# A change to a kernel

A Trainium2 kernel in raw Bass. Each change is traced through the code before it is run; then its result is given, and at the end why.

## The inputs

From the reference program:

~~~python
kernel_name = 'mk_dlrm_tower_d1_rec_r8_9a555a'
~~~

The reference program's inputs, by name, type and shape:

~~~text
r_dense_x: float32 [512, 128]
ids: int32 [512, 26]
tbl_0: float32 [125000, 128]
tbl_1: float32 [1000, 128]
tbl_2: float32 [12500, 128]
tbl_3: float32 [12500, 128]
tbl_4: float32 [1250, 128]
tbl_5: float32 [1000, 128]
tbl_6: float32 [1250, 128]
tbl_7: float32 [12500, 128]
tbl_8: float32 [1000, 128]
tbl_9: float32 [1000, 128]
tbl_10: float32 [1000, 128]
tbl_11: float32 [1250, 128]
tbl_12: float32 [1000, 128]
tbl_13: float32 [1000, 128]
tbl_14: float32 [1000, 128]
tbl_15: float32 [12500, 128]
tbl_16: float32 [1000, 128]
tbl_17: float32 [12500, 128]
tbl_18: float32 [1250, 128]
tbl_19: float32 [1000, 128]
tbl_20: float32 [1250, 128]
tbl_21: float32 [12500, 128]
tbl_22: float32 [12500, 128]
tbl_23: float32 [1250, 128]
tbl_24: float32 [1250, 128]
tbl_25: float32 [1000, 128]
W_top1: float32 [479, 512]
b_top1: float32 [512]
W_top2: float32 [512, 256]
b_top2: float32 [256]
W_top3: float32 [256, 1]
~~~

## The kernel

This version passes the check below.

~~~python
from contextlib import ExitStack
import concourse.bass as bass
from concourse import mybir
P = 128
B = 512
D = 128
NTAB = 26
F = NTAB + 1
DENSE = NTAB
PAIRS = F * (F - 1) // 2
N1, N2 = 512, 256
TILES = B // P
S = 32
SLOTS = P // S
BANK = 512
HALF = S // 2
C1, C2 = N1 // P, N2 // P
LOOKUP = [1, 5, 8, 9, 10, 12, 13, 14, 16, 19, 25]
NL = len(LOOKUP)
VOC = 1000
VC = 8
VK = VOC // VC
VM = VK // 16 * 16
VD = 3
ACHUNKS = [2] * NL
ABEFORE = [sum(ACHUNKS[:_k]) for _k in range(NL + 1)]
AWAY = 2
RAW = 3
WARM = 12
ROWB = 3
GATHER = [f for f in range(NTAB) if f not in LOOKUP]
NGA = len(GATHER)
GROUPS = [GATHER[_n:_n + 4] for _n in range(0, NGA, 4)]
NG = len(GROUPS)
ORDER = GATHER + LOOKUP + [DENSE]
SLOT_OF = {f: n for n, f in enumerate(ORDER)}
GROUPS_AFTER = {1: [0], 2: [1], 3: [2], 4: [3], 5: [4], 6: [5], 7: [6], 8: [7], 10: [8]}
FI = F - 1
GSIZE = [3, 3, 3, 3, 3, 3, 4, 4]
GFROM = [sum(GSIZE[:_g]) for _g in range(len(GSIZE))]
GPITCH = [_a + _m for _a, _m in zip(GFROM, GSIZE)]
GAT = [sum(_m * _p for _m, _p in zip(GSIZE[:_g], GPITCH)) for _g in range(len(GSIZE) + 1)]
ZC = 3
ZK = GAT[-1] // ZC
assert ZK * ZC == GAT[-1] and ZK <= P and sum(GSIZE) == FI
AHALF = 5
JHALF = GFROM[AHALF]
def pair_rows():
    row = {(a, b): a * (2 * F - a - 1) // 2 + b - a - 1 for a in range(F) for b in range(a + 1, F)}
    out = [None] * (ZC * P)
    for g, size in enumerate(GSIZE):
        for m in range(size):
            j = GFROM[g] + m + 1
            for i in range(j):
                c, n = divmod(GAT[g] + m * GPITCH[g] + i, ZK)
                out[c * P + n] = row[tuple(sorted((ORDER[i], ORDER[j])))]
    return out
def build(nc, denseT_in, ids, ids_lookup, tables, W1, W2, small, y):
    fp32 = mybir.dt.float32
    fp32r = mybir.dt.float32r
    u32 = mybir.dt.uint32
    i32 = mybir.dt.int32
    i16 = mybir.dt.int16
    ALU = mybir.AluOpType
    ACT = mybir.ActivationFunctionType
    with ExitStack() as ctx:
        def sb(name, shape, dt=fp32):
            return ctx.enter_context(nc.sbuf_tensor(name, shape, dt))
        def ps(name, shape):
            return ctx.enter_context(nc.psum_tensor(name, shape, fp32))
        def sem(name):
            return ctx.enter_context(nc.semaphore(name))
        ids_sb = sb("ids_sb", [P, TILES, NTAB], i32)
        ids_bc = sb("ids_bc", [P, NL, B], i16)
        rows = sb("rows", [P, ROWB, NGA, D])
        ident = sb("ident", [P, P])
        ident_r = sb("ident_r", [P, P], fp32r)
        vnr_i = sb("vnr_i", [P, VC], i32)
        vnr = sb("vnr", [P, VC])
        table_raw = sb("table_raw", [VK, RAW, VC, D])
        table_hi = sb("table_hi", [VK, 2, VC, D], fp32r)
        table_lo = sb("table_lo", [VK, 2, VC, D], fp32r)
        onehot = sb("onehot", [VK, 2, VC, B], fp32r)
        away = sb("away", [VK, 2, AWAY, B])
        featT = sb("featT", [P, TILES, F, P])
        denseT = sb("denseT", [P, TILES, P])
        gramT = sb("gramT", [P, FI, S])
        z = sb("z", [P, 2, GAT[-1]])
        zT = sb("zT", [P, ZC, 2, P])
        w1 = sb("w1", [P, ZC + 1, N1])
        w2 = sb("w2", [P, C1, N2])
        consts = sb("consts", [P, C1 + C2 + C2])
        h1T = sb("h1T", [P, 2, C1, P])
        h2T = sb("h2T", [P, 2, C2, P])
        y_row = sb("y_row", [1, P, TILES])
        b1c, b2c, w3 = consts[:, 0:C1], consts[:, C1:C1 + C2], consts[:, C1 + C2:]
        ps_tp = [ps(f"ps_tp{i}", [P, 4, P]) for i in range(2)]
        ps_gram = ps("ps_gram", [P, 2, BANK])
        ps_z = ps("ps_z", [P, BANK // P, P])
        ps_h1 = [ps(f"ps_h1{i}", [P, TILES, P]) for i in range(2)]
        ps_h2_bank = ps("ps_h2", [P, BANK // P, P])
        vnr_ps = ps_h1[1][0:VK, 0, 0:VC]
        last_z = [ps_tp[0][:, 0, :], ps_z[:, 1, :], ps_gram[:, 0, 0:P]]
        ps_h2 = [ps_h2_bank] * (TILES - 1) + [ps_tp[1]]
        table_bank = [ps_gram[:, k % 2, :] for k in range(NL)]
        ids_in = sem("ids_in")
        bc_in = [sem(f"bc_in_{i}") for i in range(3)]
        dense_in = sem("dense_in")
        dense_used = sem("dense_used")
        w1_in = sem("w1_in")
        w2_in = sem("w2_in")
        small_in = sem("small_in")
        raw_in = [sem(f"raw_in_{i}") for i in range(RAW)]
        ident_zero = sem("ident_zero")
        ident_ready = sem("ident_ready")
        ident_r_ready = sem("ident_r_ready")
        vnr_ready = sem("vnr_ready")
        vnr_copied = sem("vnr_copied")
        rows_in = [[sem(f"rows_in_{t}_{g}") for g in range(len(GROUPS))] for t in range(TILES)]
        hi_done = sem("hi_done")
        lo_done = sem("lo_done")
        onehot_dve = sem("onehot_dve")
        away_done = sem("away_done")
        warm_done = sem("warm_done")
        onehot_act = sem("onehot_act")
        table_done = sem("table_done")
        table_used = sem("table_used")
        group_done = sem("group_done")
        group_used = sem("group_used")
        gram_done = sem("gram_done")
        gramT_done = sem("gramT_done")
        z_done = sem("z_done")
        z_act = sem("z_act")
        ztp_done = sem("ztp_done")
        zT_done = sem("zT_done")
        ztp_last = sem("ztp_last")
        zT_act = sem("zT_act")
        zT_dve = sem("zT_dve")
        h1_done = sem("h1_done")
        h1_relu = sem("h1_relu")
        h2_done = sem("h2_done")
        h2_relu = sem("h2_relu")
        y_done = sem("y_done")
        y_copied = sem("y_copied")
        y_out = sem("y_out")
        def square(g):
            return gramT[:, GFROM[g]:GFROM[g] + GSIZE[g], 0:GPITCH[g]]
        def packed(t, g):
            return z[:, t % 2, GAT[g]:GAT[g + 1]].rearrange("p (j i) -> p j i", i=GPITCH[g])
        def bc_ready(k):
            return bc_in[min(k, 2)], 16
        block = ctx.enter_context(nc.Block())
        @block.sync
        def _(sp):
            def load_table(k):
                src = tables[LOOKUP[k]].rearrange("(k c) d -> k c d", c=VC)
                if k >= RAW:
                    sp.wait_ge(hi_done, k - RAW + 1)
                    sp.wait_ge(lo_done, k - RAW + 1)
                sp.dma_start(table_raw[0:VM, k % RAW], src[0:VM]).then_inc(raw_in[k % RAW], 16)
                sp.dma_start(table_raw[VM:VK, k % RAW], src[VM:VK]).then_inc(raw_in[k % RAW], 16)
            def spread_ids(a, b, sem):
                sp.dma_start(ids_bc[:, a:b, :].rearrange("p k b -> p (k b)"),
                             ids_lookup[:, a * B:b * B].broadcast_to([P, (b - a) * B])).then_inc(sem, 16)
            def load_w1(c):
                sp.dma_start(w1[:, c, :], W1[:, c, :]).then_inc(w1_in, 16)
            def load_w2(c):
                sp.dma_start(w2[:, 2 * c:2 * c + 2, :], W2[:, 2 * c:2 * c + 2, :]).then_inc(w2_in, 16)
            sp.dma_start(ids_sb[:, :, :], ids.rearrange("(p t) f -> p t f", t=TILES)).then_inc(ids_in, 16)
            spread_ids(0, 1, bc_in[0])
            load_table(0)
            spread_ids(1, 2, bc_in[1])
            load_table(1)
            spread_ids(2, NL, bc_in[2])
            load_table(2)
            sp.dma_start(denseT[:, :, :], denseT_in.rearrange("d (t p) -> d t p", p=P)).then_inc(dense_in, 16)
            for c in range(ZC + 1):
                load_table(RAW + c)
                load_w1(c)
            for c in range(C1 // 2):
                load_table(RAW + ZC + 1 + c)
                load_w2(c)
            sp.dma_start(consts[:, :], small).then_inc(small_in, 16)
            for k in range(RAW + ZC + 1 + C1 // 2, NL):
                load_table(k)
            sp.wait_ge(y_copied, TILES)
            sp.dma_start(y.rearrange("(a b) o -> a (b o)", a=1), y_row[:, :, :].rearrange("a p t -> a (p t)")
                         ).then_inc(y_out, 16)
            sp.wait_ge(y_out, 16)
        @block.gpsimd
        def _(pool):
            nc.gpsimd.memset(ident[:, :], 0.0).then_inc(ident_zero, 1)
            nc.gpsimd.iota(vnr_i[:, :], pattern=[[1, VC]], base=0, channel_multiplier=VC).then_inc(vnr_ready, 1)
            pool.wait_ge(ident_zero, 1)
            nc.gpsimd.affine_select(out=ident[:, :], in_=ident[:, :], compare_op=ALU.not_equal, fill=1.0,
                                    base=0, pattern=[[-1, P]], channel_multiplier=1).then_inc(ident_ready, 1)
            pool.wait_ge(ids_in, 16)
            for t in range(TILES):
                if t >= ROWB:
                    pool.wait_ge(group_done, NG * (t - ROWB + 1))
                for n, f in enumerate(GATHER):
                    nc.gpsimd.indirect_dma_start(
                        out=rows[:, t % ROWB, n, :], out_offset=None, in_=tables[f],
                        in_offset=bass.IndirectOffsetOnAxis(ap=ids_sb[:, t, f:f + 1].bitcast(u32), axis=0),
                    ).then_inc(rows_in[t][n // 4], 16)
        @block.tensor
        def _(pe):
            def keep_busy(count, bank=ps_z):
                for _ in range(count):
                    nc.tensor.matmul(bank[:, 0:ZC, :], ident_r[:, :],
                                     ident_r[:, :].rearrange("k (o p) -> k o p", o=1).broadcast_to([P, ZC, P]),
                                     start=True, stop=True)
            def lookup(k):
                if k >= 2:
                    pe.wait_ge(table_used, k - 1)
                pe.wait_ge(hi_done, k + 1)
                for n in range(2 * VC):
                    part, c = (n // VC, n % VC) if k == 0 else (n % 2, n // 2)
                    if c in (0, VD) and part == 0:
                        pe.wait_ge(onehot_dve, 2 * k + c // VD + 1)
                    if c >= VC - ACHUNKS[k] and part == 0:
                        pe.wait_ge(onehot_act, ABEFORE[k + 1] - VC + c + 1)
                    if n == (VC if k == 0 else 1):
                        pe.wait_ge(lo_done, k + 1)
                    last = nc.tensor.matmul(table_bank[k][:, :], (table_hi, table_lo)[part][:, k % 2, c, :],
                                            onehot[:, k % 2, c, :], start=n == 0, stop=n == 2 * VC - 1)
                last.then_inc(table_done, 1)
            def transpose_group(n):
                t, g = n // NG, n % NG
                if n >= 2:
                    pe.wait_ge(group_used, n - 1)
                pe.wait_ge(rows_in[t][g], 16 * len(GROUPS[g]))
                for k in range(len(GROUPS[g])):
                    last = nc.tensor.transpose(ps_tp[n % 2][:, k, :], rows[:, t % ROWB, 4 * g + k, :], ident[:, :])
                last.then_inc(group_done, 1)
            def gram(t, bank):
                if bank == 0:
                    pe.wait_ge(group_used, NG * (t + 1))
                    pe.wait_ge(table_used, NL)
                    pe.wait_ge(dense_used, 1)
                    if t >= 1:
                        pe.wait_ge(gramT_done, t)
                for k in range(HALF):
                    for s in range(SLOTS):
                        p = s * S + bank * HALF + k
                        last = nc.tensor.matmul(ps_gram[s * S:s * S + FI, bank, k * FI:(k + 1) * FI], featT[:, t, 0:FI, p],
                                                featT[:, t, 1:F, p], start=True, stop=True, tile_position=(0, s * S))
                last.then_inc(gram_done, 1)
            def transpose_z(t):
                pe.wait_ge(z_done, t + 1)
                if t >= 1:
                    pe.wait_ge(zT_done, t)
                for c in range(ZC):
                    last = nc.tensor.transpose(ps_z[0:ZK, c, :], z[:, t % 2, c * ZK:(c + 1) * ZK], ident[:, :])
                last.then_inc(ztp_done, 1)
            def transpose_last_z(c):
                t = TILES - 1
                if c == 0:
                    pe.wait_ge(z_act, AHALF)
                else:
                    pe.wait_ge(z_done, t + c)
                if c == 1:
                    pe.wait_ge(zT_done, t)
                nc.tensor.transpose(last_z[c][0:ZK], z[:, t % 2, c * ZK:(c + 1) * ZK], ident[:, :]).then_inc(ztp_last, 1)
            def layer1_dense(t, half):
                if t == 0:
                    pe.wait_ge(w1_in, 16 * (ZC + 1))
                    pe.wait_ge(table_done, NL)
                else:
                    pe.wait_ge(h1_relu, C1 * (t - 1) + C1 // 2 * (half + 1))
                for n in range(C1 // 2):
                    m = slice((half * C1 // 2 + n) * P, (half * C1 // 2 + n + 1) * P)
                    nc.tensor.matmul(ps_h1[half][:, n, :], w1[:, ZC, m], denseT[:, t, :], start=n == 0, stop=False)
            def layer1_pairs(t, half, c):
                for n in range(C1 // 2):
                    m = slice((half * C1 // 2 + n) * P, (half * C1 // 2 + n + 1) * P)
                    last = nc.tensor.matmul(ps_h1[half][:, n, :], w1[0:ZK, c, m], zT[0:ZK, c, t % 2, :],
                                            start=False, stop=n == C1 // 2 - 1 and c == ZC - 1)
                if c == ZC - 1:
                    last.then_inc(h1_done, 1)
            def dense(t):
                layer1_dense(t, 0)
                layer1_dense(t, 1)
            def pairs(t):
                pe.wait_ge(zT_done, t + 1)
                for half in range(2):
                    for c in range(ZC):
                        layer1_pairs(t, half, c)
            def layer2(t, chunks=range(C1)):
                if t == 0:
                    pe.wait_ge(w2_in, 16 * C1 // 2)
                elif t < TILES - 1 and chunks[0] == 0:
                    pe.wait_ge(y_copied, t)
                for c in chunks:
                    pe.wait_ge(h1_relu, C1 * t + c + 1)
                    for n in range(C2):
                        last = nc.tensor.matmul(ps_h2[t][:, n, :], w2[:, c, n * P:(n + 1) * P], h1T[:, t % 2, c, :],
                                                start=c == 0 and n == 0, stop=c == C1 - 1 and n == C2 - 1)
                if chunks[-1] == C1 - 1:
                    last.then_inc(h2_done, 1)
            def layer3(t):
                pe.wait_ge(h2_relu, C2 * (t + 1))
                for c in range(C2):
                    last = nc.tensor.matmul(ps_h2[t][0:1, C2, :], w3[:, c:c + 1], h2T[:, t % 2, c, :],
                                            start=c == 0, stop=c == C2 - 1)
                last.then_inc(y_done, 1)
            pe.wait_ge(ident_r_ready, 1)
            keep_busy(WARM)
            pe.wait_ge(ident_ready, 1)
            for k in range(NL):
                lookup(k)
                for n in GROUPS_AFTER.get(k, []):
                    transpose_group(n)
            gram(0, 0)
            transpose_group(2 * NG + 1)
            gram(0, 1)
            dense(0)
            gram(1, 0)
            transpose_z(0)
            pairs(0)
            gram(1, 1)
            layer2(0)
            transpose_group(2 * NG + 2)
            transpose_z(1)
            dense(1)
            layer3(0)
            pairs(1)
            transpose_group(2 * NG + 3)
            layer2(1)
            gram(2, 0)
            layer3(1)
            transpose_group(3 * NG)
            gram(2, 1)
            dense(2)
            transpose_group(3 * NG + 1)
            transpose_z(2)
            pairs(2)
            layer2(2)
            transpose_group(3 * NG + 2)
            layer3(2)
            dense(3)
            pe.wait_ge(y_copied, TILES - 1)
            keep_busy(12, ps_h2_bank)
            transpose_group(3 * NG + 3)
            t = TILES - 1
            gram(t, 0)
            gram(t, 1)
            keep_busy(6, ps_h2_bank)
            for c in range(ZC):
                transpose_last_z(c)
                if c == 1:
                    pe.wait_ge(zT_act, 1)
                    layer1_pairs(t, 0, 0)
                    layer1_pairs(t, 1, 0)
            for c in range(1, ZC):
                pe.wait_ge(zT_dve, c)
                for half in range(2):
                    layer1_pairs(t, half, c)
            layer2(t)
            layer3(t)
        @block.scalar
        def _(act):
            def split_hi(k):
                act.wait_ge(raw_in[k % RAW], 32 * (k // RAW + 1))
                if k >= 2:
                    act.wait_ge(table_done, k - 1)
                nc.scalar.copy(table_hi[:, k % 2], table_raw[:, k % RAW]).then_inc(hi_done, 1)
            def write_away(k):
                act.wait_ge(*bc_ready(k))
                if k >= 2:
                    act.wait_ge(onehot_act, ABEFORE[k - 1])
                for a in range(ACHUNKS[k]):
                    c = VC - ACHUNKS[k] + a
                    nc.scalar.activation(away[:, k % 2, a, :], ids_bc[0:VK, k, :], ACT.Abs,
                                         scale=-1.0, bias=vnr[0:VK, c:c + 1]).then_inc(away_done, 1)
            def write_onehot(k):
                if k >= 2:
                    act.wait_ge(table_done, k - 1)
                for a in range(ACHUNKS[k]):
                    act.wait_ge(away_done, ABEFORE[k] + a + 1)
                    nc.scalar.activation(onehot[:, k % 2, VC - ACHUNKS[k] + a, :], away[:, k % 2, a, :], ACT.Relu,
                                         scale=-1.0, bias=1.0).then_inc(onehot_act, 1)
            def copy_table(k):
                act.wait_ge(table_done, k + 1)
                nc.scalar.copy(featT[:, :, SLOT_OF[LOOKUP[k]], :],
                               table_bank[k].rearrange("d (t p) -> d t p", p=P)).then_inc(table_used, 1)
            def copy_dense():
                act.wait_ge(dense_in, 16)
                nc.scalar.copy(featT[:, :, SLOT_OF[DENSE], :], denseT[:, :, :]).then_inc(dense_used, 1)
            def copy_group(n):
                t, g = n // NG, n % NG
                m = len(GROUPS[g])
                act.wait_ge(group_done, n + 1)
                nc.scalar.copy(featT[:, t, 4 * g:4 * g + m, :], ps_tp[n % 2][:, 0:m, :]).then_inc(group_used, 1)
            def relu1(t, half):
                if t == 0:
                    act.wait_ge(small_in, 16)
                act.wait_ge(h1_done, 2 * t + half + 1)
                for n in range(half * C1 // 2, (half + 1) * C1 // 2):
                    nc.scalar.activation(h1T[:, t % 2, n, :], ps_h1[n // 2][:, n % 2, :], ACT.Relu,
                                         bias=b1c[:, n:n + 1]).then_inc(h1_relu, 1)
            def relu2(t):
                act.wait_ge(h2_done, t + 1)
                for n in range(C2):
                    nc.scalar.activation(h2T[:, t % 2, n, :], ps_h2[t][:, n, :], ACT.Relu,
                                         bias=b2c[:, n:n + 1]).then_inc(h2_relu, 1)
            act.wait_ge(vnr_copied, 1)
            nc.scalar.activation(away[:, 0, 0, 0:VC], vnr[0:VK, :], ACT.Abs).then_inc(warm_done, 1)
            act.wait_ge(warm_done, 1)
            write_away(0)
            write_onehot(0)
            split_hi(0)
            write_away(1)
            split_hi(1)
            for k in range(1, NL):
                write_onehot(k)
                if k == 2:
                    copy_dense()
                if k + 1 < NL:
                    write_away(k + 1)
                    split_hi(k + 1)
                copy_table(k - 1)
                for n in GROUPS_AFTER.get(k - 1, []):
                    copy_group(n)
            copy_table(NL - 1)
            copy_group(2 * NG)
            copy_group(2 * NG + 1)
            for t in range(2):
                for half in range(2):
                    relu1(t, half)
                if t == 0:
                    relu2(0)
                    copy_group(2 * NG + 2)
            copy_group(2 * NG + 3)
            relu2(1)
            copy_group(3 * NG)
            copy_group(3 * NG + 1)
            for half in range(2):
                relu1(2, half)
            relu2(2)
            copy_group(3 * NG + 2)
            copy_group(3 * NG + 3)
            t = TILES - 1
            act.wait_ge(gramT_done, t + 1)
            act.wait_ge(ztp_done, t - 1)
            for g in range(AHALF):
                nc.scalar.copy(packed(t, g), square(g)).then_inc(z_act, 1)
            act.wait_ge(ztp_last, 1)
            act.wait_ge(h1_done, 2 * (t - 1))
            nc.scalar.copy(zT[0:ZK, 0, t % 2, :], last_z[0][0:ZK]).then_inc(zT_act, 1)
            relu1(t, 0)
            relu1(t, 1)
            relu2(t)
        @block.vector
        def _(dve):
            def split_lo(k):
                dve.wait_ge(hi_done, k + 1)
                if k >= 2:
                    dve.wait_ge(table_done, k - 1)
                nc.vector.tensor_tensor(table_lo[:, k % 2], table_raw[:, k % RAW], table_hi[:, k % 2].bitcast(fp32),
                                        ALU.subtract).then_inc(lo_done, 1)
            def write_onehot(k, c):
                dve.wait_ge(*bc_ready(k))
                if k >= 2:
                    dve.wait_ge(table_done, k - 1)
                end = VD if c == 0 else VC - ACHUNKS[k]
                part = [VK, end - c, B]
                nc.vector.tensor_tensor(
                    onehot[:, k % 2, c:end, :],
                    ids_bc[0:VK, k, :].rearrange("k (o b) -> k o b", o=1).broadcast_to(part),
                    vnr_ps[:, c:end].rearrange("k (c o) -> k c o", o=1).broadcast_to(part),
                    ALU.is_equal).then_inc(onehot_dve, 1)
            def table(k):
                write_onehot(k, 0)
                split_lo(k)
                write_onehot(k, VD)
            def transpose_gram(t, low=0, high=FI):
                dve.wait_ge(gram_done, 2 * (t + 1))
                if t >= 1:
                    dve.wait_ge(z_done, t)
                nc.vector.transpose(gramT[:, low:high, :],
                                    ps_gram[:, :, 0:HALF * FI].rearrange("p b (q j) -> p j b q", j=FI)[:, low:high]
                                    ).then_inc(gramT_done, 1)
            def pack_pairs(t, groups=range(len(GSIZE))):
                dve.wait_ge(gramT_done, min(t, TILES - 1) + (2 if t == TILES - 1 else 1))
                if t >= 2:
                    dve.wait_ge(ztp_done, t - 1)
                for g in groups:
                    last = nc.vector.tensor_copy(packed(t, g), square(g))
                last.then_inc(z_done, 1)
            def copy_zT(t):
                dve.wait_ge(ztp_done, t + 1)
                if t >= 2:
                    dve.wait_ge(h1_done, 2 * (t - 1))
                nc.vector.tensor_copy(zT[0:ZK, :, t % 2, :], ps_z[0:ZK, 0:ZC, :]).then_inc(zT_done, 1)
            def copy_last_zT(c):
                t = TILES - 1
                dve.wait_ge(ztp_last, c + 1)
                dve.wait_ge(h1_done, 2 * (t - 1))
                nc.vector.tensor_copy(zT[0:ZK, c, t % 2, :], last_z[c][0:ZK]).then_inc(zT_dve, 1)
            def copy_y(t):
                dve.wait_ge(y_done, t + 1)
                nc.vector.tensor_copy(y_row[:, :, t], ps_h2[t][0:1, C2, :]).then_inc(y_copied, 1)
            dve.wait_ge(vnr_ready, 1)
            nc.vector.tensor_copy(vnr[:, :], vnr_i[:, :]).then_inc(vnr_copied, 1)
            nc.vector.tensor_copy(vnr_ps, vnr_i[0:VK, :]).then_inc(vnr_copied, 1)
            dve.wait_ge(ident_ready, 1)
            nc.vector.tensor_copy(ident_r[:, :], ident[:, :]).then_inc(ident_r_ready, 1)
            dve.wait_ge(vnr_copied, 2)
            write_onehot(0, 0)
            write_onehot(0, VD)
            split_lo(0)
            for k in range(1, NL):
                table(k)
            for t in range(2):
                transpose_gram(t)
                pack_pairs(t)
                copy_zT(t)
            copy_y(0)
            copy_y(1)
            transpose_gram(2)
            pack_pairs(2)
            copy_zT(2)
            copy_y(2)
            transpose_gram(TILES - 1, 0, JHALF)
            transpose_gram(TILES - 1, JHALF, FI)
            pack_pairs(TILES - 1, range(AHALF, AHALF + 2))
            pack_pairs(TILES - 1, range(AHALF + 2, len(GSIZE)))
            copy_last_zT(1)
            copy_last_zT(2)
            copy_y(TILES - 1)
_INS = ["denseT", "ids", "ids_lookup"] + [f"tbl_{i}" for i in range(NTAB)] + ["W1", "W2", "small"]
def kernel(**inputs):
    import numpy as _np
    import concourse.bacc as _bacc
    from concourse import mybir as _mybir
    from concourse.bass_utils import run_bass_kernel_spmd as _run
    a = {name: _np.ascontiguousarray(value) for name, value in inputs.items()}
    a["denseT"] = a["r_dense_x"].reshape(P, TILES, D).transpose(2, 1, 0).reshape(D, B)
    by_feature = a["ids"].reshape(P, TILES, NTAB).transpose(2, 1, 0)[_np.array(LOOKUP)]
    a["ids_lookup"] = _np.ascontiguousarray(by_feature).view(_np.int16).reshape(1, NL * B, 2)[:, :, 0]
    rows = pair_rows()
    w1 = _np.zeros(((ZC + 1) * P, N1), _np.float32)
    kept = _np.array([n for n, r in enumerate(rows) if r is not None])
    w1[kept] = a["W_top1"][_np.array([r for r in rows if r is not None])]
    w1[ZC * P:] = a["W_top1"][PAIRS:]
    a["W1"] = w1.reshape(ZC + 1, P, N1).transpose(1, 0, 2)
    a["W2"] = a["W_top2"].reshape(C1, P, N2).transpose(1, 0, 2)
    a["small"] = _np.concatenate([a["b_top1"].reshape(C1, P).T, a["b_top2"].reshape(C2, P).T,
                                  a["W_top3"].reshape(C2, P).T], axis=1)
    nc = _bacc.Bacc("TRN2", target_bir_lowering=False, num_devices=1)
    arrays, aps = {}, []
    for name in _INS:
        x = _np.ascontiguousarray(a[name])
        arrays[f"in_{name}"] = x
        aps.append(nc.dram_tensor(f"in_{name}", x.shape, _mybir.dt.from_np(x.dtype), kind="ExternalInput").ap())
    y = nc.dram_tensor("out_y", (B, 1), _mybir.dt.float32, kind="ExternalOutput").ap()
    build(nc, aps[0], aps[1], aps[2], aps[3:3 + NTAB], *aps[3 + NTAB:], y)
    r = _run(nc, [arrays], core_ids=[0])
    return r.results[0]["out_y"]
~~~

## The check

Each version is built for the chip and then run in the instruction-level simulator with its race detector on. The run must end, and the outputs must be finite and agree with the reference within bounds. A version can fail by a data race, a semaphore race, a deadlock, NaN or inf, wrong values, a read of memory that it has not written, or a refusal by the build. The simulator fills memory that was never written with NaN and refuses most reads of bytes that still belong to an earlier tile.

## Change 1, to the kernel above

~~~diff
--- before.py
+++ after.py
@@ -17,6 +17,8 @@
 C1, C2 = N1 // P, N2 // P
 LOOKUP = [1, 5, 8, 9, 10, 12, 13, 14, 16, 19, 25]
 NL = len(LOOKUP)
+FULL = 9
+LATER_T = 1
 VOC = 1000
 VC = 8
 VK = VOC // VC
@@ -28,13 +30,17 @@
 RAW = 3
 WARM = 12
 ROWB = 3
-GATHER = [f for f in range(NTAB) if f not in LOOKUP]
+RUN = 4
+GATHER = [f for f in range(NTAB) if f not in LOOKUP] + LOOKUP[FULL:]
 NGA = len(GATHER)
-GROUPS = [GATHER[_n:_n + 4] for _n in range(0, NGA, 4)]
-NG = len(GROUPS)
-ORDER = GATHER + LOOKUP + [DENSE]
+ORDER = GATHER + LOOKUP[:FULL] + [DENSE]
 SLOT_OF = {f: n for n, f in enumerate(ORDER)}
-GROUPS_AFTER = {1: [0], 2: [1], 3: [2], 4: [3], 5: [4], 6: [5], 7: [6], 8: [7], 10: [8]}
+GROUPS = [[4, 4, 4, 3, 2], [4, 4, 4, 3], [4, 4, 4, 3], [4, 4, 4, 2, 1]]
+GROUP_AT = [(_t, _g, sum(GROUPS[_t][:_g]), _m) for _t in range(TILES) for _g, _m in enumerate(GROUPS[_t])]
+FIRST = [sum(len(_g) for _g in GROUPS[:_t]) for _t in range(TILES + 1)]
+GROUPS_AFTER = {1: [0], 2: [1], 3: [2], 4: [3, 4], 6: [5], 7: [6], 8: [7]}
+def first_tile(k):
+    return 0 if k < FULL else LATER_T
 FI = F - 1
 GSIZE = [3, 3, 3, 3, 3, 3, 4, 4]
 GFROM = [sum(GSIZE[:_g]) for _g in range(len(GSIZE))]
@@ -55,7 +61,7 @@
                 c, n = divmod(GAT[g] + m * GPITCH[g] + i, ZK)
                 out[c * P + n] = row[tuple(sorted((ORDER[i], ORDER[j])))]
     return out
-def build(nc, denseT_in, ids, ids_lookup, tables, W1, W2, small, y):
+def build(nc, denseT_in, ids, ids_lookup, tables, W1, W2, b1, b2w3_in, y):
     fp32 = mybir.dt.float32
     fp32r = mybir.dt.float32r
     u32 = mybir.dt.uint32
@@ -82,27 +88,29 @@
         table_lo = sb("table_lo", [VK, 2, VC, D], fp32r)
         onehot = sb("onehot", [VK, 2, VC, B], fp32r)
         away = sb("away", [VK, 2, AWAY, B])
-        featT = sb("featT", [P, TILES, F, P])
+        featT = sb("featT", [P, TILES, P // RUN, F, RUN])
         denseT = sb("denseT", [P, TILES, P])
         gramT = sb("gramT", [P, FI, S])
         z = sb("z", [P, 2, GAT[-1]])
         zT = sb("zT", [P, ZC, 2, P])
         w1 = sb("w1", [P, ZC + 1, N1])
         w2 = sb("w2", [P, C1, N2])
-        consts = sb("consts", [P, C1 + C2 + C2])
+        b1c = sb("b1c", [P, C1])
+        b2w3 = sb("b2w3", [P, 2, N2])
         h1T = sb("h1T", [P, 2, C1, P])
-        h2T = sb("h2T", [P, 2, C2, P])
-        y_row = sb("y_row", [1, P, TILES])
-        b1c, b2c, w3 = consts[:, 0:C1], consts[:, C1:C1 + C2], consts[:, C1 + C2:]
+        h2b = sb("h2b", [P, N2])
+        h2w = sb("h2w", [P, N2])
+        y_sb = sb("y_sb", [P, TILES])
         ps_tp = [ps(f"ps_tp{i}", [P, 4, P]) for i in range(2)]
         ps_gram = ps("ps_gram", [P, 2, BANK])
         ps_z = ps("ps_z", [P, BANK // P, P])
         ps_h1 = [ps(f"ps_h1{i}", [P, TILES, P]) for i in range(2)]
-        ps_h2_bank = ps("ps_h2", [P, BANK // P, P])
+        ps_h2_bank = ps("ps_h2", [P, BANK])
         vnr_ps = ps_h1[1][0:VK, 0, 0:VC]
         last_z = [ps_tp[0][:, 0, :], ps_z[:, 1, :], ps_gram[:, 0, 0:P]]
-        ps_h2 = [ps_h2_bank] * (TILES - 1) + [ps_tp[1]]
-        table_bank = [ps_gram[:, k % 2, :] for k in range(NL)]
+        ps_h2 = [ps_h2_bank[:, 0:N2]] * (TILES - 1) + [ps_tp[1][:, 0:2, :].rearrange("p a b -> p (a b)")]
+        later_bank = [ps_h2_bank, ps_z[:, :, :].rearrange("d c p -> d (c p)")]
+        table_bank = [ps_gram[:, k % 2, :] for k in range(FULL)] + later_bank
         ids_in = sem("ids_in")
         bc_in = [sem(f"bc_in_{i}") for i in range(3)]
         dense_in = sem("dense_in")
@@ -116,7 +124,7 @@
         ident_r_ready = sem("ident_r_ready")
         vnr_ready = sem("vnr_ready")
         vnr_copied = sem("vnr_copied")
-        rows_in = [[sem(f"rows_in_{t}_{g}") for g in range(len(GROUPS))] for t in range(TILES)]
+        rows_in = [[sem(f"rows_in_{t}_{g}") for g in range(len(GROUPS[t]))] for t in range(TILES)]
         hi_done = sem("hi_done")
         lo_done = sem("lo_done")
         onehot_dve = sem("onehot_dve")
@@ -139,9 +147,8 @@
         h1_done = sem("h1_done")
         h1_relu = sem("h1_relu")
         h2_done = sem("h2_done")
-        h2_relu = sem("h2_relu")
-        y_done = sem("y_done")
-        y_copied = sem("y_copied")
+        h2_biased = sem("h2_biased")
+        y_ready = sem("y_ready")
         y_out = sem("y_out")
         def square(g):
             return gramT[:, GFROM[g]:GFROM[g] + GSIZE[g], 0:GPITCH[g]]
@@ -180,12 +187,13 @@
             for c in range(C1 // 2):
                 load_table(RAW + ZC + 1 + c)
                 load_w2(c)
-            sp.dma_start(consts[:, :], small).then_inc(small_in, 16)
+            sp.dma_start(b1c[:, :], b1).then_inc(small_in, 16)
+            sp.dma_start(b2w3[:, :, :].rearrange("p a n -> p (a n)"), b2w3_in.broadcast_to([P, 2 * N2])).then_inc(small_in, 16)
             for k in range(RAW + ZC + 1 + C1 // 2, NL):
                 load_table(k)
-            sp.wait_ge(y_copied, TILES)
-            sp.dma_start(y.rearrange("(a b) o -> a (b o)", a=1), y_row[:, :, :].rearrange("a p t -> a (p t)")
-                         ).then_inc(y_out, 16)
+            sp.wait_ge(y_ready, TILES)
+            with nc.allow_non_contiguous_dma(reason="four results of a sample row are 16 bytes"):
+                sp.dma_start(y.rearrange("(p t) o -> p (t o)", t=TILES), y_sb[:, :]).then_inc(y_out, 16)
             sp.wait_ge(y_out, 16)
         @block.gpsimd
         def _(pool):
@@ -197,22 +205,29 @@
             pool.wait_ge(ids_in, 16)
             for t in range(TILES):
                 if t >= ROWB:
-                    pool.wait_ge(group_done, NG * (t - ROWB + 1))
-                for n, f in enumerate(GATHER):
-                    nc.gpsimd.indirect_dma_start(
-                        out=rows[:, t % ROWB, n, :], out_offset=None, in_=tables[f],
-                        in_offset=bass.IndirectOffsetOnAxis(ap=ids_sb[:, t, f:f + 1].bitcast(u32), axis=0),
-                    ).then_inc(rows_in[t][n // 4], 16)
+                    pool.wait_ge(group_done, FIRST[t - ROWB + 1])
+                for g, count in enumerate(GROUPS[t]):
+                    at = sum(GROUPS[t][:g])
+                    for n in range(at, at + count):
+                        f = GATHER[n]
+                        nc.gpsimd.indirect_dma_start(
+                            out=rows[:, t % ROWB, n, :], out_offset=None, in_=tables[f],
+                            in_offset=bass.IndirectOffsetOnAxis(ap=ids_sb[:, t, f:f + 1].bitcast(u32), axis=0),
+                        ).then_inc(rows_in[t][g], 16)
         @block.tensor
         def _(pe):
+            h2_thirds = ps_h2_bank[:, :].rearrange("p (c n) -> p c n", n=P)
             def keep_busy(count, bank=ps_z):
                 for _ in range(count):
                     nc.tensor.matmul(bank[:, 0:ZC, :], ident_r[:, :],
                                      ident_r[:, :].rearrange("k (o p) -> k o p", o=1).broadcast_to([P, ZC, P]),
                                      start=True, stop=True)
             def lookup(k):
-                if k >= 2:
+                if 2 <= k < FULL:
                     pe.wait_ge(table_used, k - 1)
+                elif k == FULL + 1:
+                    pe.wait_ge(zT_done, 1)
+                at = first_tile(k) * P
                 pe.wait_ge(hi_done, k + 1)
                 for n in range(2 * VC):
                     part, c = (n // VC, n % VC) if k == 0 else (n % 2, n // 2)
@@ -222,32 +237,34 @@
                         pe.wait_ge(onehot_act, ABEFORE[k + 1] - VC + c + 1)
                     if n == (VC if k == 0 else 1):
                         pe.wait_ge(lo_done, k + 1)
-                    last = nc.tensor.matmul(table_bank[k][:, :], (table_hi, table_lo)[part][:, k % 2, c, :],
-                                            onehot[:, k % 2, c, :], start=n == 0, stop=n == 2 * VC - 1)
+                    last = nc.tensor.matmul(table_bank[k][:, at:B], (table_hi, table_lo)[part][:, k % 2, c, :],
+                                            onehot[:, k % 2, c, at:B], start=n == 0, stop=n == 2 * VC - 1)
                 last.then_inc(table_done, 1)
             def transpose_group(n):
-                t, g = n // NG, n % NG
+                t, g, at, m = GROUP_AT[n]
                 if n >= 2:
                     pe.wait_ge(group_used, n - 1)
-                pe.wait_ge(rows_in[t][g], 16 * len(GROUPS[g]))
-                for k in range(len(GROUPS[g])):
-                    last = nc.tensor.transpose(ps_tp[n % 2][:, k, :], rows[:, t % ROWB, 4 * g + k, :], ident[:, :])
+                pe.wait_ge(rows_in[t][g], 16 * m)
+                for k in range(m):
+                    last = nc.tensor.transpose(ps_tp[n % 2][:, k, :], rows[:, t % ROWB, at + k, :], ident[:, :])
                 last.then_inc(group_done, 1)
             def gram(t, bank):
                 if bank == 0:
-                    pe.wait_ge(group_used, NG * (t + 1))
-                    pe.wait_ge(table_used, NL)
+                    pe.wait_ge(group_used, FIRST[t + 1])
+                    pe.wait_ge(table_used, FULL if t < LATER_T else NL)
                     pe.wait_ge(dense_used, 1)
                     if t >= 1:
                         pe.wait_ge(gramT_done, t)
                 for k in range(HALF):
                     for s in range(SLOTS):
                         p = s * S + bank * HALF + k
-                        last = nc.tensor.matmul(ps_gram[s * S:s * S + FI, bank, k * FI:(k + 1) * FI], featT[:, t, 0:FI, p],
-                                                featT[:, t, 1:F, p], start=True, stop=True, tile_position=(0, s * S))
+                        last = nc.tensor.matmul(ps_gram[s * S:s * S + FI, bank, k * FI:(k + 1) * FI], featT[:, t, p // RUN, 0:FI, p % RUN],
+                                                featT[:, t, p // RUN, 1:F, p % RUN], start=True, stop=True, tile_position=(0, s * S))
                 last.then_inc(gram_done, 1)
             def transpose_z(t):
                 pe.wait_ge(z_done, t + 1)
+                if t == 1:
+                    pe.wait_ge(table_used, NL)
                 if t >= 1:
                     pe.wait_ge(zT_done, t)
                 for c in range(ZC):
@@ -286,66 +303,64 @@
                 for half in range(2):
                     for c in range(ZC):
                         layer1_pairs(t, half, c)
-            def layer2(t, chunks=range(C1)):
+            def layer2(t):
                 if t == 0:
                     pe.wait_ge(w2_in, 16 * C1 // 2)
-                elif t < TILES - 1 and chunks[0] == 0:
-                    pe.wait_ge(y_copied, t)
-                for c in chunks:
+                    pe.wait_ge(table_used, FULL + 1)
+                elif t < TILES - 1:
+                    pe.wait_ge(y_ready, t)
+                else:
+                    pe.wait_ge(group_used, FIRST[TILES])
+                    nc.tensor.matmul(ps_h2[t], ident[:, :], b2w3[:, 0, :], start=True, stop=False)
+                for c in range(C1):
                     pe.wait_ge(h1_relu, C1 * t + c + 1)
-                    for n in range(C2):
-                        last = nc.tensor.matmul(ps_h2[t][:, n, :], w2[:, c, n * P:(n + 1) * P], h1T[:, t % 2, c, :],
-                                                start=c == 0 and n == 0, stop=c == C1 - 1 and n == C2 - 1)
-                if chunks[-1] == C1 - 1:
-                    last.then_inc(h2_done, 1)
-            def layer3(t):
-                pe.wait_ge(h2_relu, C2 * (t + 1))
-                for c in range(C2):
-                    last = nc.tensor.matmul(ps_h2[t][0:1, C2, :], w3[:, c:c + 1], h2T[:, t % 2, c, :],
-                                            start=c == 0, stop=c == C2 - 1)
-                last.then_inc(y_done, 1)
+                    last = nc.tensor.matmul(ps_h2[t], h1T[:, t % 2, c, :], w2[:, c, :],
+                                            start=c == 0 and t < TILES - 1, stop=c == C1 - 1)
+                last.then_inc(h2_done, 1)
             pe.wait_ge(ident_r_ready, 1)
             keep_busy(WARM)
             pe.wait_ge(ident_ready, 1)
-            for k in range(NL):
+            for k in range(FULL):
                 lookup(k)
                 for n in GROUPS_AFTER.get(k, []):
                     transpose_group(n)
             gram(0, 0)
-            transpose_group(2 * NG + 1)
+            lookup(FULL)
+            transpose_group(FIRST[2] - 1)
             gram(0, 1)
             dense(0)
-            gram(1, 0)
+            transpose_group(FIRST[2])
             transpose_z(0)
             pairs(0)
+            transpose_group(FIRST[2] + 1)
+            lookup(FULL + 1)
+            layer2(0)
+            gram(1, 0)
+            transpose_group(FIRST[2] + 2)
+            dense(1)
             gram(1, 1)
-            layer2(0)
-            transpose_group(2 * NG + 2)
+            transpose_group(FIRST[2] + 3)
             transpose_z(1)
-            dense(1)
-            layer3(0)
+            transpose_group(FIRST[3])
             pairs(1)
-            transpose_group(2 * NG + 3)
+            gram(2, 0)
             layer2(1)
-            gram(2, 0)
-            layer3(1)
-            transpose_group(3 * NG)
+            transpose_group(FIRST[3] + 1)
             gram(2, 1)
             dense(2)
-            transpose_group(3 * NG + 1)
             transpose_z(2)
+            transpose_group(FIRST[3] + 2)
             pairs(2)
+            transpose_group(FIRST[3] + 3)
             layer2(2)
-            transpose_group(3 * NG + 2)
-            layer3(2)
             dense(3)
-            pe.wait_ge(y_copied, TILES - 1)
-            keep_busy(12, ps_h2_bank)
-            transpose_group(3 * NG + 3)
+            pe.wait_ge(y_ready, TILES - 1)
+            keep_busy(4, h2_thirds)
+            transpose_group(FIRST[3] + 4)
             t = TILES - 1
             gram(t, 0)
             gram(t, 1)
-            keep_busy(6, ps_h2_bank)
+            keep_busy(6, h2_thirds)
             for c in range(ZC):
                 transpose_last_z(c)
                 if c == 1:
@@ -357,7 +372,6 @@
                 for half in range(2):
                     layer1_pairs(t, half, c)
             layer2(t)
-            layer3(t)
         @block.scalar
         def _(act):
             def split_hi(k):
@@ -369,77 +383,82 @@
                 act.wait_ge(*bc_ready(k))
                 if k >= 2:
                     act.wait_ge(onehot_act, ABEFORE[k - 1])
+                at = first_tile(k) * P
                 for a in range(ACHUNKS[k]):
                     c = VC - ACHUNKS[k] + a
-                    nc.scalar.activation(away[:, k % 2, a, :], ids_bc[0:VK, k, :], ACT.Abs,
+                    nc.scalar.activation(away[:, k % 2, a, at:B], ids_bc[0:VK, k, at:B], ACT.Abs,
                                          scale=-1.0, bias=vnr[0:VK, c:c + 1]).then_inc(away_done, 1)
             def write_onehot(k):
                 if k >= 2:
                     act.wait_ge(table_done, k - 1)
+                at = first_tile(k) * P
                 for a in range(ACHUNKS[k]):
                     act.wait_ge(away_done, ABEFORE[k] + a + 1)
-                    nc.scalar.activation(onehot[:, k % 2, VC - ACHUNKS[k] + a, :], away[:, k % 2, a, :], ACT.Relu,
+                    nc.scalar.activation(onehot[:, k % 2, VC - ACHUNKS[k] + a, at:B], away[:, k % 2, a, at:B], ACT.Relu,
                                          scale=-1.0, bias=1.0).then_inc(onehot_act, 1)
             def copy_table(k):
+                t = first_tile(k)
                 act.wait_ge(table_done, k + 1)
-                nc.scalar.copy(featT[:, :, SLOT_OF[LOOKUP[k]], :],
-                               table_bank[k].rearrange("d (t p) -> d t p", p=P)).then_inc(table_used, 1)
+                nc.scalar.copy(featT[:, t:TILES, :, SLOT_OF[LOOKUP[k]], :].rearrange("d t p r -> d (t p) r"),
+                               table_bank[k][:, t * P:B].rearrange("d (p r) -> d p r", r=RUN)).then_inc(table_used, 1)
             def copy_dense():
                 act.wait_ge(dense_in, 16)
-                nc.scalar.copy(featT[:, :, SLOT_OF[DENSE], :], denseT[:, :, :]).then_inc(dense_used, 1)
+                nc.scalar.copy(featT[:, :, :, SLOT_OF[DENSE], :].rearrange("d t p r -> d (t p) r"),
+                               denseT[:, :, :].rearrange("d t (p r) -> d (t p) r", r=RUN)).then_inc(dense_used, 1)
             def copy_group(n):
-                t, g = n // NG, n % NG
-                m = len(GROUPS[g])
+                t, g, at, m = GROUP_AT[n]
                 act.wait_ge(group_done, n + 1)
-                nc.scalar.copy(featT[:, t, 4 * g:4 * g + m, :], ps_tp[n % 2][:, 0:m, :]).then_inc(group_used, 1)
+                nc.scalar.copy(featT[:, t, :, at:at + m, :].rearrange("d p f r -> d f p r"),
+                               ps_tp[n % 2][:, 0:m, :].rearrange("d f (p r) -> d f p r", r=RUN)).then_inc(group_used, 1)
             def relu1(t, half):
                 if t == 0:
-                    act.wait_ge(small_in, 16)
+                    act.wait_ge(small_in, 32)
                 act.wait_ge(h1_done, 2 * t + half + 1)
                 for n in range(half * C1 // 2, (half + 1) * C1 // 2):
                     nc.scalar.activation(h1T[:, t % 2, n, :], ps_h1[n // 2][:, n % 2, :], ACT.Relu,
                                          bias=b1c[:, n:n + 1]).then_inc(h1_relu, 1)
-            def relu2(t):
-                act.wait_ge(h2_done, t + 1)
-                for n in range(C2):
-                    nc.scalar.activation(h2T[:, t % 2, n, :], ps_h2[t][:, n, :], ACT.Relu,
-                                         bias=b2c[:, n:n + 1]).then_inc(h2_relu, 1)
             act.wait_ge(vnr_copied, 1)
             nc.scalar.activation(away[:, 0, 0, 0:VC], vnr[0:VK, :], ACT.Abs).then_inc(warm_done, 1)
             act.wait_ge(warm_done, 1)
             write_away(0)
+            split_hi(0)
             write_onehot(0)
-            split_hi(0)
             write_away(1)
             split_hi(1)
-            for k in range(1, NL):
+            for k in range(1, FULL):
                 write_onehot(k)
                 if k == 2:
                     copy_dense()
-                if k + 1 < NL:
-                    write_away(k + 1)
-                    split_hi(k + 1)
+                write_away(k + 1)
+                split_hi(k + 1)
                 copy_table(k - 1)
                 for n in GROUPS_AFTER.get(k - 1, []):
                     copy_group(n)
-            copy_table(NL - 1)
-            copy_group(2 * NG)
-            copy_group(2 * NG + 1)
-            for t in range(2):
-                for half in range(2):
-                    relu1(t, half)
-                if t == 0:
-                    relu2(0)
-                    copy_group(2 * NG + 2)
-            copy_group(2 * NG + 3)
-            relu2(1)
-            copy_group(3 * NG)
-            copy_group(3 * NG + 1)
-            for half in range(2):
-                relu1(2, half)
-            relu2(2)
-            copy_group(3 * NG + 2)
-            copy_group(3 * NG + 3)
+            write_onehot(FULL)
+            copy_table(FULL - 1)
+            for n in GROUPS_AFTER[FULL - 1]:
+                copy_group(n)
+            write_away(FULL + 1)
+            split_hi(FULL + 1)
+            write_onehot(FULL + 1)
+            copy_table(FULL)
+            copy_group(FIRST[2] - 1)
+            copy_group(FIRST[2])
+            relu1(0, 0)
+            relu1(0, 1)
+            copy_group(FIRST[2] + 1)
+            copy_table(FULL + 1)
+            copy_group(FIRST[2] + 2)
+            copy_group(FIRST[2] + 3)
+            copy_group(FIRST[3])
+            relu1(1, 0)
+            relu1(1, 1)
+            copy_group(FIRST[3] + 1)
+            copy_group(FIRST[3] + 2)
+            relu1(2, 0)
+            relu1(2, 1)
+            copy_group(FIRST[3] + 3)
+            copy_group(FIRST[3] + 4)
             t = TILES - 1
             act.wait_ge(gramT_done, t + 1)
             act.wait_ge(ztp_done, t - 1)
@@ -450,7 +469,6 @@
             nc.scalar.copy(zT[0:ZK, 0, t % 2, :], last_z[0][0:ZK]).then_inc(zT_act, 1)
             relu1(t, 0)
             relu1(t, 1)
-            relu2(t)
         @block.vector
         def _(dve):
             def split_lo(k):
@@ -463,11 +481,12 @@
                 dve.wait_ge(*bc_ready(k))
                 if k >= 2:
                     dve.wait_ge(table_done, k - 1)
+                at = first_tile(k) * P
                 end = VD if c == 0 else VC - ACHUNKS[k]
-                part = [VK, end - c, B]
+                part = [VK, end - c, B - at]
                 nc.vector.tensor_tensor(
-                    onehot[:, k % 2, c:end, :],
-                    ids_bc[0:VK, k, :].rearrange("k (o b) -> k o b", o=1).broadcast_to(part),
+                    onehot[:, k % 2, c:end, at:B],
+                    ids_bc[0:VK, k, at:B].rearrange("k (o b) -> k o b", o=1).broadcast_to(part),
                     vnr_ps[:, c:end].rearrange("k (c o) -> k c o", o=1).broadcast_to(part),
                     ALU.is_equal).then_inc(onehot_dve, 1)
             def table(k):
@@ -498,9 +517,19 @@
                 dve.wait_ge(ztp_last, c + 1)
                 dve.wait_ge(h1_done, 2 * (t - 1))
                 nc.vector.tensor_copy(zT[0:ZK, c, t % 2, :], last_z[c][0:ZK]).then_inc(zT_dve, 1)
-            def copy_y(t):
-                dve.wait_ge(y_done, t + 1)
-                nc.vector.tensor_copy(y_row[:, :, t], ps_h2[t][0:1, C2, :]).then_inc(y_copied, 1)
+            def finish(t):
+                dve.wait_ge(h2_done, t + 1)
+                if t == 0:
+                    dve.wait_ge(small_in, 32)
+                src = ps_h2[t]
+                if t < TILES - 1:
+                    if t >= 1:
+                        dve.wait_ge(y_ready, t)
+                    nc.vector.tensor_tensor(h2b[:, :], ps_h2[t], b2w3[:, 0, :], ALU.add).then_inc(h2_biased, 1)
+                    dve.wait_ge(h2_biased, t + 1)
+                    src = h2b[:, :]
+                nc.vector.scalar_tensor_tensor(h2w[:, :], src, 0.0, b2w3[:, 1, :], op0=ALU.max, op1=ALU.mult,
+                                               accum_out=y_sb[:, t:t + 1]).then_inc(y_ready, 1)
             dve.wait_ge(vnr_ready, 1)
             nc.vector.tensor_copy(vnr[:, :], vnr_i[:, :]).then_inc(vnr_copied, 1)
             nc.vector.tensor_copy(vnr_ps, vnr_i[0:VK, :]).then_inc(vnr_copied, 1)
@@ -510,26 +539,29 @@
             write_onehot(0, 0)
             write_onehot(0, VD)
             split_lo(0)
-            for k in range(1, NL):
+            for k in range(1, FULL + 1):
                 table(k)
-            for t in range(2):
-                transpose_gram(t)
-                pack_pairs(t)
-                copy_zT(t)
-            copy_y(0)
-            copy_y(1)
+            transpose_gram(0)
+            pack_pairs(0)
+            copy_zT(0)
+            table(FULL + 1)
+            finish(0)
+            transpose_gram(1)
+            pack_pairs(1)
+            copy_zT(1)
+            finish(1)
             transpose_gram(2)
             pack_pairs(2)
             copy_zT(2)
-            copy_y(2)
+            finish(2)
             transpose_gram(TILES - 1, 0, JHALF)
             transpose_gram(TILES - 1, JHALF, FI)
             pack_pairs(TILES - 1, range(AHALF, AHALF + 2))
             pack_pairs(TILES - 1, range(AHALF + 2, len(GSIZE)))
             copy_last_zT(1)
             copy_last_zT(2)
-            copy_y(TILES - 1)
-_INS = ["denseT", "ids", "ids_lookup"] + [f"tbl_{i}" for i in range(NTAB)] + ["W1", "W2", "small"]
+            finish(TILES - 1)
+_INS = ["denseT", "ids", "ids_lookup"] + [f"tbl_{i}" for i in range(NTAB)] + ["W1", "W2", "b1", "b2w3"]
 def kernel(**inputs):
     import numpy as _np
     import concourse.bacc as _bacc
@@ -546,8 +578,8 @@
     w1[ZC * P:] = a["W_top1"][PAIRS:]
     a["W1"] = w1.reshape(ZC + 1, P, N1).transpose(1, 0, 2)
     a["W2"] = a["W_top2"].reshape(C1, P, N2).transpose(1, 0, 2)
-    a["small"] = _np.concatenate([a["b_top1"].reshape(C1, P).T, a["b_top2"].reshape(C2, P).T,
-                                  a["W_top3"].reshape(C2, P).T], axis=1)
+    a["b1"] = a["b_top1"].reshape(C1, P).T
+    a["b2w3"] = _np.concatenate([a["b_top2"], a["W_top3"][:, 0]]).reshape(1, 2 * N2)
     nc = _bacc.Bacc("TRN2", target_bir_lowering=False, num_devices=1)
     arrays, aps = {}, []
     for name in _INS:
~~~

### Trace

1. The diff, hunk by hunk.
- Constants: `FULL = 9`, `LATER_T = 1`, `RUN = 4`. `GATHER` grows to 17. `GROUPS` becomes per tile, with `GROUP_AT`, `FIRST` and `first_tile` added.
- `build` signature: `small` becomes `b1`, `b2w3_in`.
- Buffers: `featT` becomes [P, 4, 32, 27, 4]. `b1c`, `b2w3`, `h2b`, `h2w`, `y_sb` are new. `ps_h2_bank` is flat. `table_bank` 9 and 10 move to `ps_h2_bank` and `ps_z`.
- Semaphores: `rows_in` per tile. `h2_biased` and `y_ready` replace `h2_relu`, `y_done`, `y_copied`.
- Sync: two small loads (32 in total) and a new store of y.
- Pool: gathers follow `GROUPS[t]`.
- PE helpers: `lookup`, `transpose_group`, `gram`, `transpose_z` and `layer2` are edited; `layer3` is gone.
- PE program: reordered.
- ACT: partial tables, new `featT` patterns, reordered sequence, no `relu2`.
- DVE: partial one-hots, `finish`, reordered sequence.
- Host: `b1` and `b2w3` arrays.

2. Group arithmetic. `LOOKUP` has 11 entries, so 15 + 2 = 17 gathered features. Tile 0: 4+4+4+3+2 = 17. Tiles 1 and 2: 15. Tile 3: 4+4+4+2+1 = 15. `FIRST` = [0, 5, 9, 13, 18]. Slots 15 and 16 of tiles 1 to 3 come from lookups 9 and 10 through `SLOT_OF`, and `copy_table` starts at `t = first_tile(k)` = 1. Coverage is complete.

3. Group order. PE issues 0, 1, 2, 3, 4, 5, 6, 7 inside the loop, then 8, 9, 10, 11, 12, 13, 14, 15, 16, 17. ACT copies them in the same order. The counting semaphores `group_done` and `group_used` therefore keep their meaning.

4. Space. Per-partition bytes: ids_sb 416, ids_bc 11264, rows 26112, the idents 1024, vnr pair 64, table_raw 12288, hi and lo 16384, onehot 32768, away 8192, featT 55296, denseT 2048, gramT 3328, z 3048, zT 3072, w1 8192, w2 4096, b1c and b2w3 2064, h1T 4096, h2b/h2w/y_sb 2064. The total is 195816, under the roughly 208 KiB the Trainium skill's SBUF page gives as usable. PSUM still holds 2+2+1+2+1 = 8 banks.

5. Operand shapes. `featT[:, t:TILES, :, s, :]` merges t and p because the stride of t is 32 times that of p. `copy_group` uses partition plus three free dims. A gram operand steps four elements. `scalar_tensor_tensor` in `finish` has at most one PSUM tensor input, as does the add before it. Nothing here is illegal by the PSUM page.

6. Loop on PE and ACT, k = 0 to 8. Does the swap of `split_hi(0)` and `write_onehot(0)` matter? Both precede any wait on `table_done`, so no. First trips: lookup(0) needs `hi_done` 1, `onehot_act` 2, `onehot_dve` 2 and `lo_done` 1, all produced without PE. Middle trip: after lookup(4), transpose_group(3) waits `group_used` 2 and transpose_group(4) waits 3. ACT copies group 2 in its iteration 4, after `split_hi(5)`, which needs `table_done` 4, from lookup(3), already issued. Last trip: lookup(8) waits `table_used` 7, copied in ACT iteration 7. The loop runs through.

7. After the loop. `gram(0, 0)` waits `group_used` 5, `table_used` 9 and `dense_used` 1. ACT reaches `copy_table(FULL - 1)` after `write_onehot(9)`, which needs only `table_done` 8. This opens. Does gram overwrite an uncopied table in `ps_gram`? Tables 7 and 8 are both counted in `table_used` 9, so no.

8. `lookup(FULL)`: k = 9, no bank wait, target `ps_h2_bank`, which nothing has touched before. It needs `hi_done` 10 (from ACT iteration 8), `onehot_act` 20 and the DVE part, from `table(9)` in `range(1, FULL + 1)`. It completes and `table_done` becomes 10. transpose_group(8) waits `group_used` 7, supplied by ACT. `gram(0, 1)` has no wait of its own; `gram_done` becomes 2.

9. Next on PE is `dense(0)`, which calls `layer1_dense(0, 0)`. That helper sits between the hunk ending at old line 253 and the one starting at 286. Both have an offset of +17, so its text is unchanged:
`pe.wait_ge(w1_in, 16 * (ZC + 1))`
`pe.wait_ge(table_done, NL)`
`NL` is still `len(LOOKUP)` = 11. The question is who raises `table_done` from 10 to 11. The only increment is `last.then_inc(table_done, 1)` in `lookup`. The eleventh call is `lookup(FULL + 1)`, placed on PE after `dense(0)`, `transpose_group(FIRST[2])`, `transpose_z(0)`, `pairs(0)` and `transpose_group(FIRST[2] + 1)`. PE's own stream holds that call behind this wait, so the count stays at 10.

10. Could another engine release it? ACT passes `split_hi(10)` (needs `table_done` 9), `write_onehot(10)`, `copy_table(9)` (needs 10) and `copy_group(8)`, then stops at `copy_group(9)` for `group_done` 10. DVE runs `transpose_gram(0)` and `pack_pairs(0)`, then stops in `copy_zT(0)` at `ztp_done` 1, which PE issues after `dense(0)`. Pool and SP increment neither. Sync ends at `y_ready` 4. All are blocked behind PE.

11. The wait also protected `vnr_ps`, which lies in `ps_h1[1]` and is read by DVE's `table(FULL + 1)` after `copy_zT(0)`. Dense writes to `ps_h1[1]` would overwrite `vnr_ps` before that read in the new order, but PE never passes the wait, so that fault is not met.

12. Remaining places, briefly. Before the stall, does `copy_table(9)` writing `featT` race with `gram(0, ·)` reading? It writes tiles 1 to 3 and gram reads tile 0, so the bytes are disjoint. Pool's tile 3 gathers wait `group_done` 5, which covers all tile 0 readers. One-hot slot 0 for k = 10 waits `table_done` 9, past lookup(8). No earlier race appears.

13. Weighing. The self-wait of step 9 holds on every schedule: PE asks for eleven completed lookups with ten issued ahead of it. No build objection or earlier race was found in front of it. The forecast is a hang at `dense(0)`.

Verdict before the run: it deadlocks (chance of passing: 2 in 100).

### Result

The version deadlocked.

~~~text
DeadlockException: Deadlock detected!
simulate(): machine quiescent with 15 timeline(s) still parked — deadlock:
  Core 0: PE waits for an instruction of its own.
  Core 0: PE is stuck at I-726 (Matmult, kernel.py:290): table_done (Sem141) is 10 and must be >= 11. PE I-783 (Matmult, kernel.py:240) would add 1, but comes 46 instructions after this wait, on the same engine.
  Core 0: DVE is stuck at I-1673 (TensorCopy, kernel.py:514): ztp_done (Sem149) is 0 and must be >= 1. PE I-741 (Matmult, kernel.py:271) would add 1, but comes 12 instructions after I-726, where PE is stuck; 2 more instructions would add to it.
  Core 0: ACT is stuck at I-1514 (TensorCopy, kernel.py:411): group_done (Sem143) is 9 and must be >= 10. PE I-737 (Matmult, kernel.py:249) would add 1, but comes 9 instructions after I-726, where PE is stuck; 8 more instructions would add to it.
  Core 0: SP is stuck at I-104 (DMACopy, kernel.py:196): y_ready (Sem158) is 0 and must be >= 4. DVE I-1687 (TensorScalarPtr, kernel.py:531) would add 1, but comes 9 instructions after I-1673, where DVE is stuck; 3 more instructions would add to it.
  Core 0: PL is stuck at I-1763 (EventSemaphore, just after ke
~~~

## Trying a fix

Step 9 names this fault: PE I-726 sees `table_done` at 10, needs 11, and I-783 follows it. Waiting for `FULL + 1` keeps the new order, but step 11's fault then goes live, so the last table's `vnr_ps` read must leave the `ps_h1[1]` bank.

~~~diff
--- before.py
+++ after.py
@@ -283,5 +283,5 @@
                 if t == 0:
                     pe.wait_ge(w1_in, 16 * (ZC + 1))
-                    pe.wait_ge(table_done, NL)
+                    pe.wait_ge(table_done, FULL + 1)
                 else:
                     pe.wait_ge(h1_relu, C1 * (t - 1) + C1 // 2 * (half + 1))
@@ -488,5 +488,5 @@
                     onehot[:, k % 2, c:end, at:B],
                     ids_bc[0:VK, k, at:B].rearrange("k (o b) -> k o b", o=1).broadcast_to(part),
-                    vnr_ps[:, c:end].rearrange("k (c o) -> k c o", o=1).broadcast_to(part),
+                    (vnr_ps if k <= FULL else vnr[0:VK, :])[:, c:end].rearrange("k (c o) -> k c o", o=1).broadcast_to(part),
                     ALU.is_equal).then_inc(onehot_dve, 1)
             def table(k):
~~~

`lookup(FULL)` makes the tenth `table_done` and needs `onehot_dve` 20, so every remaining `vnr_ps` read precedes `dense(0)`. Table 10 reads `vnr` from SBUF, with the same values, covered by `vnr_copied` 2; both inputs start at partition 0 and no space is added. Later waits, recounted through `group_used` 18, `z_done` 5 and `y_ready` 4, all have suppliers in order. The remaining risk is a race in the new `finish` or `featT` patterns, never yet reached. Chance of passing: 85 in 100.

The patched version passed the check.

The run confirms the count, and shows that the kernel passes with table 10 reading `vnr`; the patched version was not run on a chip. The patch cures the fault and keeps PE's order, giving up only the PSUM read for table 10. The forecast's "never yet reached" is false for `featT`: `copy_group` and `gram(0, 0)` ran before the stall. Moving `dense(0)` alone behind `lookup(FULL + 1)` would not do, since `pairs(0)`, which adds to its sums, comes before that lookup. No run tested the `vnr` line alone.

## Why change 1 failed

The deciding rule comes from the code and the message: an engine cannot wait for an increment later in its own stream. In the passing kernel all eleven lookups preceded `dense(0)`, so the same wait could be met. A chip would hang too: the Trainium skill's TensorE page says matmuls start and complete in program order, and its debugging page names an unsatisfiable semaphore wait as a hang. Not run on a chip.

The trace in hindsight. The forecast was right. Steps 9 and 10 decided it and hold: the self-wait, and then three of the stalls the message prints, those of DVE, ACT and SP. The message also lists PL, in a line that is cut off, and step 10 gave no waiting point for Pool. Recounted: `FIRST` = [0, 5, 9, 13, 18], 195816 bytes per partition, 8 PSUM banks, `onehot_act` 20 and `hi_done` 10. Step 9 relied on lines outside the diff, but they are printed in the first kernel.

Step 11's fault on `vnr_ps` was conditional on passing the wait. The patched version does pass it with ten lookups done, and avoids the fault because table 10 reads `vnr` in SBUF. Orders after the stall were not run in the failing version; the patched version ran them and passed.

To carry over. When a producer call is moved later in one engine's program, recount each wait on its semaphore that this engine still issues ahead of it, helpers left out of the diff included. Before narrowing such a wait, find what else it guards, as `table_done` guarded `vnr_ps` inside `ps_h1[1]`.
